# Reworked start of the fused attention and MoE kernel: three query blocks interleaved over the first head pair, split first weight load, step-counted filler and queued router work

A Trainium2 kernel in raw Bass for eight cores, reviewed for correctness before it was run.

## The reference

~~~python
import numpy as np
import jax
import jax.numpy as jnp
def _softmax(x, axis=-1):
    return jax.nn.softmax(x, axis=axis)
def _gelu(x):
    return jax.nn.gelu(x, approximate=True)
def _silu(x):
    return jax.nn.silu(x)
def _sigmoid(x):
    return jax.nn.sigmoid(x)
def _layernorm(x, axis=-1, eps=1e-5):
    m = jnp.mean(x, axis=axis, keepdims=True)
    v = jnp.var(x, axis=axis, keepdims=True)
    return (x - m) / jnp.sqrt(v + eps)
def _scatter_add(tgt, idx, src, axis=0):
    return tgt.at[idx].add(src)
def _segment_sum(src, seg, n):
    return jax.ops.segment_sum(src, seg, n)
kernel_name = 'mk_seq_postln_d1_jaxref_1024_1cb6d5'
def setup_inputs(seed: int = 0):
    np.random.seed(seed)
    _w = jnp.asarray
    def _L0_attn_setup():
        import jax, jax.numpy as jnp
        import numpy as np
        NUM_HEADS = 16
        key = jax.random.key(seed)
        kx, kq, kk, kv = jax.random.split(key, 4)
        N, S, D = (2, 4096, 1024)
        scale = 1.0 / np.sqrt(D)
        x = jax.random.normal(kx, (N, S, D), dtype=jnp.float32)
        Wq = jax.random.normal(kq, (D, D), dtype=jnp.float32) * scale
        Wk = jax.random.normal(kk, (D, D), dtype=jnp.float32) * scale
        Wv = jax.random.normal(kv, (D, D), dtype=jnp.float32) * scale
        return {'x': x, 'Wq': Wq, 'Wk': Wk, 'Wv': Wv}
    _L0_attn_in = _L0_attn_setup()
    def _L0_ffn_setup():
        import jax, jax.numpy as jnp
        import numpy as np
        HIDDEN = 1024
        NUM_EXPERTS = 16
        TOP_K = 6
        EPS = 1e-10
        key = jax.random.key(seed)
        k1, k2, k3, k4 = jax.random.split(key, 4)
        tokens = jax.random.normal(k1, (4, 2048, HIDDEN), dtype=jnp.float32)
        bound = 1.0 / np.sqrt(HIDDEN)
        router_w = jax.random.uniform(k2, (NUM_EXPERTS, HIDDEN), jnp.float32, -bound, bound)
        router_b = jax.random.uniform(k3, (NUM_EXPERTS,), jnp.float32, -bound, bound)
        expert_w = jax.random.normal(k4, (NUM_EXPERTS, HIDDEN, HIDDEN), dtype=jnp.float32) / np.sqrt(HIDDEN)
        return {'tokens': tokens, 'router_w': router_w, 'router_b': router_b, 'expert_w': expert_w}
    _L0_ffn_in = _L0_ffn_setup()
    _d = {
        "L0_attn_x": _L0_attn_in["x"],
        "L0_attn_Wq": _L0_attn_in["Wq"],
        "L0_attn_Wk": _L0_attn_in["Wk"],
        "L0_attn_Wv": _L0_attn_in["Wv"],
        "L0_ffn_router_w": _L0_ffn_in["router_w"],
        "L0_ffn_router_b": _L0_ffn_in["router_b"],
        "L0_ffn_expert_w": _L0_ffn_in["expert_w"],
    }
    _x0 = _d["L0_attn_x"]
    _d["L0_attn_x"] = jax.random.normal(jax.random.fold_in(jax.random.key(seed), 1), (4, 4096, 1024), dtype=_x0.dtype)
    del _x0
    return _d
def reference(L0_attn_x, L0_attn_Wq, L0_attn_Wk, L0_attn_Wv, L0_ffn_router_w, L0_ffn_router_b, L0_ffn_expert_w):
    def _L0_attn_ref(x, Wq, Wk, Wv):
        import jax, jax.numpy as jnp
        import numpy as np
        NUM_HEADS = 16
        N, S, D = x.shape
        H = NUM_HEADS
        hd = D // H
        q = (x @ Wq.T).reshape(N, S, H, hd).transpose(0, 2, 1, 3)
        k = (x @ Wk.T).reshape(N, S, H, hd).transpose(0, 2, 1, 3)
        v = (x @ Wv.T).reshape(N, S, H, hd).transpose(0, 2, 1, 3)
        energy = jnp.einsum('nhqd,nhkd->nhqk', q, k)
        attn = jax.nn.softmax(energy / jnp.sqrt(jnp.float32(hd)), axis=3)
        out = jnp.einsum('nhql,nhld->nhqd', attn, v)
        return out.transpose(0, 2, 1, 3).reshape(N, S, D)
    def _L0_ffn_ref(tokens, router_w, router_b, expert_w):
        import jax, jax.numpy as jnp
        import numpy as np
        HIDDEN = 1024
        NUM_EXPERTS = 16
        TOP_K = 6
        EPS = 1e-10
        B, S, H = tokens.shape
        E = expert_w.shape[0]
        T = B * S
        logits = jnp.einsum('bsh,eh->bse', tokens, router_w) + router_b
        probs = jax.nn.softmax(logits, axis=-1)
        top_p, top_i = jax.lax.top_k(probs, TOP_K)
        top_p = top_p / (jnp.sum(top_p, axis=-1, keepdims=True) + EPS)
        x = tokens.reshape(T, H)
        flat_i = top_i.reshape(T, TOP_K)
        flat_p = top_p.reshape(T, TOP_K)
        gate = jnp.zeros((T, E), dtype=flat_p.dtype)
        gate = gate.at[jnp.arange(T)[:, None], flat_i].add(flat_p)
        acc = jnp.maximum(jnp.sum(gate, axis=-1), EPS)
        out = jnp.zeros_like(x)
        for e in range(E):
            out = out + x @ expert_w[e] * gate[:, e:e + 1]
        out = (out / acc[:, None]).reshape(B, S, H)
        out = out + EPS * jnp.sum(top_p, axis=-1, keepdims=True)
        return out
    x = L0_attn_x
    x = _layernorm(x + _L0_attn_ref(x, L0_attn_Wq, L0_attn_Wk, L0_attn_Wv), axis=-1)
    x = _layernorm(x + _L0_ffn_ref(x, L0_ffn_router_w, L0_ffn_router_b, L0_ffn_expert_w), axis=-1)
    return x
~~~

## The kernel before

This version passed the check below.

~~~python
import numpy as np
import ml_dtypes
import concourse.bass as bass
import concourse.mybir as mybir
from concourse.bass_utils import run_bass_kernel_spmd
dt = mybir.dt
AF = mybir.ActivationFunctionType
ALU = mybir.AluOpType
AX = mybir.AxisListType
BF16 = ml_dtypes.bfloat16
D = 1024
SQ = 4096
TOK = 2048
NE = 16
CH = 8
NPAIR = 8
NSEC = SQ // 512
NKC = SQ // 128
NQB = TOK // 256
NT = TOK // 128
WPB = NKC // 2
NWIN = NPAIR * NQB * WPB
EPS_LN = 1e-5
EPS_MOE = 1e-10
VW = 66
RING = 6
MM512 = 216.0
class Line:
    def __init__(self, sem):
        self.sem = sem
        self.n = 0
        self.fns = []
        self.passed = {}
    def do(self, fn):
        self.fns.append(fn)
    def tick(self, fn):
        self.n += 1
        self.fns.append(lambda e: fn(e).then_inc(self.sem, 1))
        return (self.sem, self.n)
    def wait(self, token):
        if token is None:
            return
        sem, v = token
        if self.passed.get(id(sem), 0) >= v:
            return
        self.passed[id(sem)] = v
        self.fns.append(lambda e: e.wait_ge(sem, v))
def build():
    nc = bass.Bass("TRN2", target_bir_lowering=False)
    d_xs = nc.dram_tensor("xs", [NSEC, 128, 4096], dt.float32, kind="ExternalInput").ap()
    d_xtm = nc.dram_tensor("xtm", [TOK, D], dt.float32, kind="ExternalInput").ap()
    d_wp = nc.dram_tensor("wp", [NPAIR, 128, 3072], dt.float32, kind="ExternalInput").ap()
    d_rw = nc.dram_tensor("rw", [128, CH * NE], dt.float32, kind="ExternalInput").ap()
    d_rb = nc.dram_tensor("rb", [128, 2 * NE], dt.float32, kind="ExternalInput").ap()
    d_ew = nc.dram_tensor("ew", [NE, 128, CH * D], dt.float32, kind="ExternalInput").ap()
    d_idb = nc.dram_tensor("idb", [128, 128], dt.bfloat16, kind="ExternalInput").ap()
    d_y = nc.dram_tensor("y", [TOK, D], dt.float32, kind="ExternalOutput").ap()
    cms = []
    def alloc(name, shape, dtype, psum=False):
        cm = nc.psum_tensor(name, shape, dtype) if psum else nc.sbuf_tensor(name, shape, dtype)
        cms.append(cm)
        return cm.__enter__()
    def mksem(name):
        cm = nc.semaphore(name)
        cms.append(cm)
        return cm.__enter__()
    idb = alloc("s_idb", [128, 128], dt.bfloat16)
    rwb = alloc("s_rwb", [128, CH * NE], dt.bfloat16)
    rb2 = alloc("s_rb2", [128, 2 * NE], dt.float32)
    XT = alloc("s_XT", [128, NSEC * 4096], dt.bfloat16)
    ACC = alloc("s_ACC", [128, NT * D], dt.float32)
    KV = alloc("s_KV", [128, 2 * (SQ + NKC * 2 * VW + TOK)], dt.bfloat16)
    WP = alloc("s_WP", [128, 2 * 3072], dt.bfloat16)
    PR = alloc("s_PR", [128, RING * 1024], dt.bfloat16)
    X1B = alloc("s_X1B", [128, 2 * D], dt.bfloat16)
    OB = alloc("s_OB", [128, 2 * 264], dt.float32)
    TMP = alloc("s_TMP", [128, 256], dt.float32)
    RZ = alloc("s_RZ", [128, 4], dt.float32)
    GT = alloc("s_GT", [128, NT * NE], dt.float32)
    EP2 = alloc("s_EP2", [128, NT], dt.float32)
    ST = alloc("s_ST", [128, 12], dt.float32)
    MV = alloc("s_MV", [128, NT * 2], dt.float32)
    LV = alloc("s_LV", [128, NT], dt.float32)
    RS = alloc("s_RS", [128, NT], dt.float32)
    LG = alloc("s_LG", [128, 32], dt.float32)
    EX = alloc("s_EX", [128, 32], dt.float32)
    SL = alloc("s_SL", [128, 32], dt.float32)
    M8 = alloc("s_M8", [128, 16], dt.float32)
    SM = alloc("s_SM", [128, 20], dt.float32)
    PS = alloc("s_PS", [128, 4096], dt.float32, psum=True)
    def bank(i, w=512):
        return PS[:, i * 512: i * 512 + w]
    def kt_buf(c):
        return KV[:, (c % 2) * SQ: (c % 2 + 1) * SQ]
    VOFF = 2 * SQ
    VSZ = NKC * 2 * VW
    def v_buf(c):
        return KV[:, VOFF + (c % 2) * VSZ: VOFF + (c % 2 + 1) * VSZ]
    QOFF = VOFF + 2 * VSZ
    def q_buf(c):
        return KV[:, QOFF + (c % 2) * TOK: QOFF + (c % 2 + 1) * TOK]
    def w_buf(c, m):
        o = (c % 2) * 3072 + m * 1024
        return WP[:, o: o + 1024]
    def xsec(s):
        return XT[:, s * 4096: (s + 1) * 4096]
    def acc(t, lo=0, hi=D):
        return ACC[:, t * D + lo: t * D + hi]
    X1T = XT[:, 0:NT * D]
    EWB = [XT[:, 16384:24576], XT[:, 24576:32768], KV[:, 0:8192], KV[:, 8192:16384]]
    gC = mksem("gC")
    gX = [mksem(f"gX{s}") for s in range(NSEC)]
    gW = [mksem("gW0"), mksem("gW1")]
    gE = [mksem(f"gE{i}") for i in range(4)]
    yA = [mksem(f"yA{i}") for i in range(NQB)]
    yO = mksem("yO")
    T = Line(mksem("tS"))
    V = Line(mksem("vS"))
    S = Line(mksem("sS"))
    G = Line(mksem("pS"))
    Y = Line(mksem("yS"))
    def load(line, dst, src, sem):
        line.do(lambda e: e.dma_start(out=dst, in_=src).then_inc(sem, 16))
    def vdrain():
        V.do(lambda v: v.drain())
    w_tok = {}
    x_tok = {}
    def load_w(c, gate=None):
        G.wait(gate)
        load(G, WP[:, (c % 2) * 3072: (c % 2 + 1) * 3072], d_wp[c], gW[c % 2])
        w_tok[c] = (gW[c % 2], 16 * (c // 2 + 1))
    load_w(0)
    for s in range(NSEC):
        load(G, xsec(s), d_xs[s], gX[s])
        x_tok[s] = (gX[s], 16)
    load_w(1)
    load(G, rwb[:, :], d_rw, gC)
    load(G, idb[:, :], d_idb, gC)
    load(G, rb2[:, :], d_rb, gC)
    const_tok = (gC, 48)
    x0_tok = {}
    Y.wait(x_tok[NSEC - 2])
    for t in range(NT):
        load(Y, acc(t), d_xtm[t * 128:(t + 1) * 128, :], yA[t // 2])
        x0_tok[t // 2] = (yA[t // 2], 32)
    V.do(lambda v: v.memset(KV[:, VOFF:VOFF + 2 * VSZ], 1.0))
    vdrain()
    free = {b: [] for b in range(8)}
    fill_banks = [[4, 5, 7]]
    fu = [0]
    k_tok, q_tok, v_tok = {}, {}, {}
    unfinished = [False]
    def claim(b):
        for tok in free[b]:
            T.wait(tok)
    def fill_bank():
        b = fill_banks[0][fu[0] % len(fill_banks[0])]
        fu[0] += 1
        claim(b)
        return b
    def unit_kq(c, s, m):
        b = fill_bank()
        T.wait(w_tok[c])
        T.wait(x_tok[s])
        for dc in range(CH):
            def mm(t, dc=dc):
                return t.matmul(bank(b), w_buf(c, m)[:, dc * 128:(dc + 1) * 128],
                                xsec(s)[:, dc * 512:(dc + 1) * 512],
                                start=(dc == 0), stop=(dc == CH - 1))
            unfinished[0] = dc < CH - 1
            if dc < CH - 1:
                T.do(mm)
            else:
                done = T.tick(mm)
            if dc < CH - 1:
                yield MM512
        V.wait(done)
        dst = (kt_buf(c) if m == 0 else q_buf(c))[:, s * 512:(s + 1) * 512]
        tok = V.tick(lambda v: v.tensor_copy(dst, bank(b)))
        free[b] = [tok]
        (k_tok if m == 0 else q_tok)[(c, s)] = tok
        yield MM512
    def unit_v(c, s):
        b = fill_bank()
        T.wait(w_tok[c])
        T.wait(x_tok[s])
        for tt in range(4):
            for dc in range(CH):
                def mm(t, dc=dc, tt=tt):
                    return t.matmul(
                        PS[:, b * 512 + tt * 128: b * 512 + (tt + 1) * 128],
                        xsec(s)[:, dc * 512 + tt * 128: dc * 512 + (tt + 1) * 128],
                        w_buf(c, 2)[:, dc * 128:(dc + 1) * 128],
                        start=(dc == 0), stop=(dc == CH - 1))
                if (tt, dc) != (3, CH - 1):
                    T.do(mm)
                else:
                    done = T.tick(mm)
                unfinished[0] = (tt, dc) != (3, CH - 1)
                if dc % 4 == 3 and unfinished[0]:
                    yield MM512
        V.wait(done)
        dst = v_buf(c).rearrange("p (k h w) -> p k h w", h=2, w=VW)[:, s * 4:(s + 1) * 4, :, 0:64]
        src = bank(b).rearrange("p (k h w) -> p k h w", h=2, w=64)
        tok = V.tick(lambda v: v.tensor_copy(dst, src))
        free[b] = [tok]
        v_tok[(c, s)] = tok
        yield MM512
    def run(unit):
        for _ in unit:
            pass
    act = {}
    pending = []
    credit = [0.0]
    def fill(ns):
        credit[0] = min(credit[0] + ns, 5 * MM512)
        while pending and credit[0] >= MM512 / 2:
            cost = next(pending[0], None)
            if cost is None:
                pending.pop(0)
                continue
            credit[0] -= cost
            if not unfinished[0]:
                break
    def settle():
        while unfinished[0]:
            next(pending[0])
    def need(table, key):
        while key not in table:
            if next(pending[0], None) is None:
                pending.pop(0)
        return table[key]
    def split(n):
        c, r = divmod(n, NQB * WPB)
        qb, w = divmod(r, WPB)
        return c, qb, 2 * w
    def slot_of(n):
        return n % 2 if n < WPB else n % 3
    def scores(n):
        c, qb, kc = split(n)
        i = slot_of(n)
        claim(2 * i)
        claim(2 * i + 1)
        T.wait(need(k_tok, (c, kc // 4)))
        T.wait(need(q_tok, (c, qb // 2)))
        for k in range(2):
            for h in range(2):
                def mm(t, h=h, k=k):
                    rows = slice(h * 64, (h + 1) * 64)
                    o = (2 * i + h) * 512 + k * 256
                    return t.matmul(PS[:, o:o + 256],
                                    kt_buf(c)[rows, (kc + k) * 128:(kc + k + 1) * 128],
                                    q_buf(c)[rows, qb * 256:(qb + 1) * 256],
                                    start=True, stop=True, tile_position=(h * 64, 0))
                if (k, h) == (1, 1):
                    done = T.tick(mm)
                else:
                    T.do(mm)
        S.wait(done)
        act[n] = S.tick(lambda s: s.activation(
            PR[:, (n % RING) * 1024:(n % RING + 1) * 1024],
            PS[:, i * 1024:(i + 1) * 1024], AF.Exp, bias=-3.0, scale=0.125))
        free[2 * i] = free[2 * i + 1] = [act[n]]
    def values(n):
        c, qb, kc = split(n)
        T.wait(act[n])
        T.wait(need(v_tok, (c, kc // 4)))
        if kc == 0:
            claim(6)
        for k in range(2):
            for h in range(2):
                for q in range(2):
                    def mm(t, h=h, q=q, k=k):
                        o = 6 * 512 + (h * 2 + q) * VW
                        p = (n % RING) * 1024 + h * 512 + k * 256 + q * 128
                        v0 = ((kc + k) * 2 + h) * VW
                        return t.matmul(PS[:, o:o + 65], PR[:, p:p + 128],
                                        v_buf(c)[:, v0:v0 + 65],
                                        start=(kc + k == 0 and h == 0 and q == 0),
                                        stop=(kc + k == NKC - 1), skip_group_check=True)
                    if kc + k == NKC - 1 and h == 1 and q == 1:
                        epilogue(c, qb, T.tick(mm))
                    else:
                        T.do(mm)
    epi_tok = {}
    def epilogue(c, qb, done):
        ob = OB[:, (qb % 2) * 264:(qb % 2 + 1) * 264]
        V.wait(done)
        tok = V.tick(lambda v: v.tensor_copy(
            ob.rearrange("p (g w) -> p g w", w=VW)[:, :, 0:65],
            bank(6, 264).rearrange("p (g w) -> p g w", w=VW)[:, :, 0:65]))
        free[6] = [tok]
        epi_tok[(c, qb)] = tok
        V.wait(x0_tok[qb])
        o = ob.rearrange("p (h q w) -> p h q w", h=2, w=VW)
        rz = RZ[:, :].rearrange("p (h q) -> p h q", h=2)
        tmp = TMP[:, :].rearrange("p (h q w) -> p h q w", h=2, w=64)
        a = ACC[:, qb * 2 * D:(qb + 1) * 2 * D].rearrange("p (q w) -> p q w", q=2)
        vdrain()
        V.do(lambda v: v.reciprocal(rz, o[:, :, :, 64]))
        vdrain()
        for h in range(2):
            V.do(lambda v, h=h: v.tensor_tensor(
                tmp[:, h], o[:, h, :, 0:64],
                rz[:, h].unsqueeze(2).to_broadcast([128, 2, 64]), ALU.mult))
        vdrain()
        for h in range(2):
            lo = (2 * c + h) * 64
            V.do(lambda v, h=h, lo=lo: v.tensor_tensor(
                a[:, :, lo:lo + 64], tmp[:, h], a[:, :, lo:lo + 64], ALU.add))
    x1_tok, x1t_tok, gate_tok, mv_tok, rs_tok = {}, {}, {}, {}, {}
    def mv(t, k):
        return MV[:, t * 2 + k: t * 2 + k + 1]
    def stats(t):
        vdrain()
        for k in range(2):
            V.do(lambda v, k=k: v.bn_stats(ST[:, k * 6:(k + 1) * 6], acc(t, k * 512, (k + 1) * 512)))
        vdrain()
        mv_tok[t] = V.tick(lambda v: v.bn_aggr(MV[:, t * 2: t * 2 + 2], ST[:, :]))
    def rstd(t, n):
        S.wait(mv_tok[t + n - 1])
        var = MV[:, t * 2:(t + n) * 2].rearrange("p (i k) -> p i k", k=2)[:, :, 1]
        S.do(lambda s: s.activation(LV[:, t:t + n], var, AF.Ln, bias=eps_ap[:, :], scale=1.0))
        S.do(lambda s: s.drain())
        tok = S.tick(lambda s: s.activation(RS[:, t:t + n], LV[:, t:t + n], AF.Exp,
                                            bias=0.0, scale=-0.5))
        for i in range(n):
            rs_tok[t + i] = tok
    eps_ap = alloc("s_eps", [128, 1], dt.float32)
    V.do(lambda v: v.memset(eps_ap[:, :], EPS_LN))
    def x1b(t):
        return X1B[:, (t % 2) * D:(t % 2 + 1) * D]
    def normal1(t):
        V.wait(rs_tok[t])
        V.wait(x1t_tok.get(t - 2))
        V.do(lambda v: v.tensor_scalar(x1b(t), acc(t), mv(t, 0), RS[:, t:t + 1],
                                       ALU.subtract, ALU.mult))
        x1_tok[t] = V.tick(lambda v: v.tensor_scalar(acc(t), acc(t), mv(t, 0), RS[:, t:t + 1],
                                                     ALU.subtract, ALU.mult))
    def turn1(t, half):
        T.wait(x1_tok[t])
        T.wait(const_tok)
        b = fill_bank()
        for cc in range(4):
            def mm(t_, cc=cc):
                d0 = (half * 4 + cc) * 128
                return t_.matmul(PS[:, b * 512 + cc * 128: b * 512 + (cc + 1) * 128],
                                 x1b(t)[:, d0:d0 + 128], idb[:, :], start=True, stop=True)
            if cc < 3:
                T.do(mm)
            else:
                done = T.tick(mm)
        V.wait(done)
        dst = X1T[:, t * D + half * 512: t * D + (half + 1) * 512]
        x1t_tok[t] = V.tick(lambda v: v.tensor_copy(dst, bank(b)))
        free[b] = [x1t_tok[t]]
    lg_tok = {}
    def logits(qb):
        b = fill_bank()
        T.wait(x1t_tok[qb * 2 + 1])
        for i in range(2):
            t = qb * 2 + i
            for dc in range(CH):
                def mm(t_, t=t, i=i, dc=dc):
                    return t_.matmul(PS[:, b * 512 + i * NE: b * 512 + (i + 1) * NE],
                                     X1T[:, t * D + dc * 128: t * D + (dc + 1) * 128],
                                     rwb[:, dc * NE:(dc + 1) * NE],
                                     start=(dc == 0), stop=(dc == CH - 1))
                if (i, dc) != (1, CH - 1):
                    T.do(mm)
                else:
                    done = T.tick(mm)
        V.wait(done)
        V.wait(const_tok)
        free[b] = [V.tick(lambda v: v.tensor_tensor(LG[:, :], bank(b, 2 * NE), rb2[:, :], ALU.add))]
        l3 = LG[:, :].rearrange("p (i e) -> p i e", i=2)
        vdrain()
        V.do(lambda v: v.reduce_max(SM[:, 0:2], l3, axis=AX.X))
        vdrain()
        lg_tok[qb] = V.tick(lambda v: v.tensor_tensor(
            l3, l3, SM[:, 0:2].unsqueeze(2).to_broadcast([128, 2, NE]), ALU.subtract))
    ex_tok = {}
    def router_exp(qb):
        S.wait(lg_tok[qb])
        ex_tok[qb] = S.tick(lambda s: s.activation(EX[:, :], LG[:, :], AF.Exp, bias=0.0, scale=1.0))
    def gating(qb):
        V.wait(ex_tok[qb])
        e3 = EX[:, :].rearrange("p (i e) -> p i e", i=2)
        s3 = SL[:, :].rearrange("p (i e) -> p i e", i=2)
        m3 = M8[:, :].rearrange("p (i k) -> p i k", i=2)
        def sm(k):
            return SM[:, k * 2:(k + 1) * 2]
        def wide(ap):
            return ap.unsqueeze(2).to_broadcast([128, 2, NE])
        V.do(lambda v: v.reduce_sum(sm(1), e3, axis=AX.X))
        for i in range(2):
            V.do(lambda v, i=i: v.max(M8[:, i * 8:(i + 1) * 8], EX[:, i * NE:(i + 1) * NE]))
        vdrain()
        V.do(lambda v: v.reciprocal(sm(2), sm(1)))
        V.do(lambda v: v.reduce_sum(sm(3), m3[:, :, 0:6], axis=AX.X))
        V.do(lambda v: v.tensor_tensor(s3, e3, m3[:, :, 5:6].to_broadcast([128, 2, NE]), ALU.is_ge))
        vdrain()
        V.do(lambda v: v.tensor_tensor(sm(4), sm(3), sm(2), ALU.mult))
        vdrain()
        V.do(lambda v: v.tensor_scalar(sm(5), sm(4), EPS_MOE, None, ALU.add))
        vdrain()
        V.do(lambda v: v.reciprocal(sm(6), sm(5)))
        vdrain()
        V.do(lambda v: v.tensor_tensor(sm(7), sm(4), sm(6), ALU.mult))
        V.do(lambda v: v.tensor_tensor(sm(8), sm(2), sm(6), ALU.mult))
        vdrain()
        V.do(lambda v: v.tensor_scalar(EP2[:, qb * 2:(qb + 1) * 2], sm(7), EPS_MOE, None, ALU.mult))
        V.do(lambda v: v.tensor_scalar(sm(9), sm(7), EPS_MOE, None, ALU.max))
        vdrain()
        V.do(lambda v: v.reciprocal(sm(1), sm(9)))
        vdrain()
        V.do(lambda v: v.tensor_tensor(sm(3), sm(8), sm(1), ALU.mult))
        vdrain()
        V.do(lambda v: v.tensor_tensor(e3, e3, wide(sm(3)), ALU.mult))
        vdrain()
        g3 = GT[:, qb * 32:(qb + 1) * 32].rearrange("p (i e) -> p i e", i=2)
        gate_tok[qb] = V.tick(lambda v: v.tensor_tensor(g3, s3, e3, ALU.mult))
        vdrain()
    e_tok = {}
    mm_end = {}
    eps_tok = {}
    early = set()
    def load_e(e, gate=None):
        G.wait(gate)
        load(G, EWB[e % 4], d_ew[e], gE[e % 4])
        e_tok[e] = (gE[e % 4], 16 * (e // 4 + 1))
    def gcol(e, t):
        return GT[:, t * NE + e: t * NE + e + 1]
    def expert_early(e, t):
        T.wait(e_tok[e])
        T.wait(x1t_tok[t])
        early.add((e, t))
        for jh in range(2):
            b = fill_bank()
            for dc in range(CH):
                def mm(t_, dc=dc, jh=jh, b=b):
                    return t_.matmul(bank(b), X1T[:, t * D + dc * 128: t * D + (dc + 1) * 128],
                                     EWB[e % 4][:, dc * D + jh * 512: dc * D + (jh + 1) * 512],
                                     start=(dc == 0), stop=(dc == CH - 1))
                unfinished[0] = dc < CH - 1
                if dc < CH - 1:
                    T.do(mm)
                else:
                    done = T.tick(mm)
                if dc < CH - 1:
                    yield MM512
            V.wait(done)
            a = acc(t, jh * 512, (jh + 1) * 512)
            free[b] = [V.tick(lambda v, a=a, b=b: v.scalar_tensor_tensor(
                a, bank(b), gcol(e, t), a, ALU.mult, ALU.add))]
            if jh == 1:
                eps_due.append((t, free[b][0]))
            yield MM512
    eps_due = []
    def add_eps(t, after):
        S.wait(after)
        eps_tok[t] = S.tick(lambda s: s.activation(acc(t), acc(t), AF.Identity,
                                                   bias=EP2[:, t:t + 1], scale=1.0))
    slots = [0]
    nslots = [3]
    def expert(e, t):
        i = slots[0] % nslots[0]
        slots[0] += 1
        o = i * 1024
        claim(2 * i)
        claim(2 * i + 1)
        T.wait(e_tok[e])
        T.wait(x1t_tok[t])
        for jh in range(2):
            for dc in range(CH):
                def mm(t_, dc=dc, jh=jh):
                    return t_.matmul(PS[:, o + jh * 512: o + (jh + 1) * 512],
                                     X1T[:, t * D + dc * 128: t * D + (dc + 1) * 128],
                                     EWB[e % 4][:, dc * D + jh * 512: dc * D + (jh + 1) * 512],
                                     start=(dc == 0), stop=(dc == CH - 1))
                if (jh, dc) != (1, CH - 1):
                    T.do(mm)
                else:
                    done = T.tick(mm)
        mm_end[e] = done
        V.wait(done)
        V.wait(gate_tok[t // 2])
        V.wait(eps_tok.get(t))
        tok = V.tick(lambda v: v.scalar_tensor_tensor(
            acc(t), PS[:, o:o + 1024], gcol(e, t), acc(t), ALU.mult, ALU.add))
        free[2 * i] = free[2 * i + 1] = [tok]
        if e == 0:
            add_eps(t, tok)
    def normal2(t):
        V.wait(rs_tok[t])
        o_tok = V.tick(lambda v: v.tensor_scalar(acc(t), acc(t), mv(t, 0), RS[:, t:t + 1],
                                                 ALU.subtract, ALU.mult))
        Y.wait(o_tok)
        load(Y, d_y[t * 128:(t + 1) * 128, :], acc(t), yO)
    later = {}
    def at(g, fn):
        later.setdefault(g, []).append(fn)
    def proj_units(c):
        return [u for s in range(NSEC) for u in
                ([unit_kq(c, s, 0), unit_v(c, s)] + ([unit_kq(c, s, 1)] if s < NQB // 2 else []))]
    per_pair = NQB * WPB
    last0 = (NPAIR - 1) * per_pair
    for qb in range(NQB - 1):
        base = (last0 + (qb + 1) * WPB) // 2 + 2
        for i in range(2):
            t = qb * 2 + i
            at(base + i, lambda t=t: stats(t))
            at(base + 3 + i, lambda t=t: normal1(t))
            at(base + 5 + i, lambda t=t: turn1(t, 0))
            at(base + 6 + i, lambda t=t: turn1(t, 1))
        at(base + 2, lambda qb=qb: rstd(qb * 2, 2))
        at(base + 8, lambda qb=qb: logits(qb))
        at(base + 9, lambda qb=qb: router_exp(qb))
        at(base + 10, lambda qb=qb: gating(qb))
        at(base + 11, lambda qb=qb: pending.extend(
            expert_early(0, t) for t in (qb * 2, qb * 2 + 1)))
    pending.extend(proj_units(0))
    todo = []
    for m in range(NWIN // 2):
        n = 2 * m
        c = n // per_pair
        r = n % per_pair
        if n == WPB:
            settle()
            fill_banks[0] = [7]
        if r == WPB * 2 and c == 0:
            while pending:
                run(pending.pop(0))
            pending.extend(proj_units(1))
        if r == 8 and 0 < c < NPAIR - 1:
            pending.extend(proj_units(c + 1))
        for k in range(2):
            scores(n + k)
            todo.append(n + k)
        ended = False
        while todo and todo[0] <= n - 2 and not (ended and todo[0] % WPB == 0):
            ended = todo[0] % WPB == WPB - 1
            values(todo.pop(0))
        fill(720.0 if c == 0 else 620.0)
        for fn in later.pop(m, []):
            settle()
            fn()
        if r == per_pair - 2 and c < NPAIR - 1:
            for unit in list(pending):
                run(unit)
            pending.clear()
            if c + 2 < NPAIR:
                load_w(c + 2, (T.sem, T.n))
            else:
                load_e(0, (T.sem, T.n))
                load_e(1)
    while todo:
        values(todo.pop(0))
    att_end = (T.sem, T.n)
    load_e(2, att_end)
    load_e(3)
    settle()
    rest = list(pending)
    pending.clear()
    for unit in rest:
        run(unit)
    for m in sorted(later):
        for fn in later.pop(m):
            fn()
    for unit in pending:
        run(unit)
    pending.clear()
    for t, tok in eps_due:
        add_eps(t, tok)
    head = [(e, t) for e in range(2) for t in range(14) if (e, t) not in early]
    def ahead():
        if head:
            expert(*head[0])
            early.add(head.pop(0))
    stats(14)
    stats(15)
    rstd(14, 2)
    ahead()
    normal1(14)
    normal1(15)
    ahead()
    for t in (14, 15):
        turn1(t, 0)
        ahead()
        turn1(t, 1)
    ahead()
    logits(7)
    router_exp(7)
    ahead()
    gating(7)
    ahead()
    nslots[0] = 4
    for e in range(NE):
        for t in range(NT):
            if (e, t) in early:
                continue
            expert(e, t)
            if e == NE - 1:
                stats(t)
                rstd(t, 1)
                if t > 0:
                    normal2(t - 1)
        if e == 1:
            load_e(4, mm_end[0])
        if e + 3 < NE and e >= 2:
            load_e(e + 3, mm_end[e - 1])
    normal2(NT - 1)
    Y.wait((yO, 16 * NT))
    G.wait((yO, 16 * NT))
    with nc.Block() as block:
        @block.sync
        def _(e):
            for fn in Y.fns:
                fn(e)
        @block.gpsimd
        def _(e):
            for fn in G.fns:
                fn(e)
        @block.tensor
        def _(e):
            for fn in T.fns:
                fn(e)
        @block.vector
        def _(e):
            for fn in V.fns:
                fn(e)
        @block.scalar
        def _(e):
            for fn in S.fns:
                fn(e)
    for cm in cms[::-1]:
        cm.__exit__(None, None, None)
    return nc
_NC = None
def kernel(L0_attn_x, L0_attn_Wq, L0_attn_Wk, L0_attn_Wv,
           L0_ffn_router_w, L0_ffn_router_b, L0_ffn_expert_w):
    global _NC
    x = np.ascontiguousarray(np.asarray(L0_attn_x, dtype=np.float32))
    def by_pair(w):
        wt = np.asarray(w, np.float32).T.reshape(CH, 128, NPAIR, 128)
        return wt.transpose(2, 1, 0, 3)
    wp = np.ascontiguousarray(np.stack(
        [by_pair(L0_attn_Wk), by_pair(L0_attn_Wq), by_pair(L0_attn_Wv)], axis=2
    ).reshape(NPAIR, 128, 3072))
    rw = np.ascontiguousarray(np.asarray(L0_ffn_router_w, np.float32).T.reshape(
        CH, 128, NE).transpose(1, 0, 2).reshape(128, CH * NE))
    rb = np.ascontiguousarray(np.broadcast_to(
        np.tile(np.asarray(L0_ffn_router_b, np.float32), 2), (128, 2 * NE)))
    ew = np.ascontiguousarray(np.asarray(L0_ffn_expert_w, np.float32).reshape(
        NE, CH, 128, D).transpose(0, 2, 1, 3).reshape(NE, 128, CH * D))
    idb = np.eye(128, dtype=BF16)
    in_maps = []
    for core in range(8):
        n, h = core // 2, core % 2
        own = x[n, h * TOK:(h + 1) * TOK]
        other = x[n, (1 - h) * TOK:(2 - h) * TOK]
        xa = np.concatenate([own, other], axis=0).reshape(NSEC, 512, CH, 128)
        in_maps.append({
            "xs": np.ascontiguousarray(xa.transpose(0, 3, 2, 1).reshape(NSEC, 128, 4096)),
            "xtm": np.ascontiguousarray(own),
            "wp": wp, "rw": rw, "rb": rb, "ew": ew, "idb": idb,
        })
    if _NC is None:
        _NC = build()
    res = run_bass_kernel_spmd(_NC, in_maps, core_ids=list(range(8)))
    out = np.concatenate([r["y"] for r in res.results], axis=0)
    return out.reshape(4, SQ, D)
~~~

## The change

The change shortens the start of the kernel by running three query blocks of the first head pair side by side. Each freshly projected 512-key section then feeds six attention windows instead of two, and each of the three blocks has its own PSUM accumulator bank. The K part of the first weight load is fetched ahead of the rest, so the first projection can start sooner. Filler work is counted in matmul steps instead of nanoseconds, and the transposes and router logits become queue units that slot between projection and expert units.

~~~diff
--- before.py
+++ after.py
@@ -18,14 +18,14 @@
 NKC = SQ // 128
 NQB = TOK // 256
 NT = TOK // 128
 WPB = NKC // 2
+LEAD = 3
 NWIN = NPAIR * NQB * WPB
 EPS_LN = 1e-5
 EPS_MOE = 1e-10
 VW = 66
 RING = 6
-MM512 = 216.0
 class Line:
     def __init__(self, sem):
         self.sem = sem
         self.n = 0
@@ -108,8 +108,9 @@
         return ACC[:, t * D + lo: t * D + hi]
     X1T = XT[:, 0:NT * D]
     EWB = [XT[:, 16384:24576], XT[:, 24576:32768], KV[:, 0:8192], KV[:, 8192:16384]]
     gC = mksem("gC")
+    gK = mksem("gK")
     gX = [mksem(f"gX{s}") for s in range(NSEC)]
     gW = [mksem("gW0"), mksem("gW1")]
     gE = [mksem(f"gE{i}") for i in range(4)]
     yA = [mksem(f"yA{i}") for i in range(NQB)]
@@ -127,13 +128,18 @@
     x_tok = {}
     def load_w(c, gate=None):
         G.wait(gate)
         load(G, WP[:, (c % 2) * 3072: (c % 2 + 1) * 3072], d_wp[c], gW[c % 2])
-        w_tok[c] = (gW[c % 2], 16 * (c // 2 + 1))
-    load_w(0)
+        for m in range(3):
+            w_tok[(c, m)] = (gW[c % 2], 16 * (c // 2 + 1))
+    load(G, WP[:, 0:1024], d_wp[0][:, 0:1024], gK)
+    w_tok[(0, 0)] = (gK, 16)
     for s in range(NSEC):
         load(G, xsec(s), d_xs[s], gX[s])
         x_tok[s] = (gX[s], 16)
+        if s == 0:
+            load(G, WP[:, 1024:3072], d_wp[0][:, 1024:3072], gW[0])
+            w_tok[(0, 1)] = w_tok[(0, 2)] = (gW[0], 16)
     load_w(1)
     load(G, rwb[:, :], d_rw, gC)
     load(G, idb[:, :], d_idb, gC)
     load(G, rb2[:, :], d_rb, gC)
@@ -145,9 +151,9 @@
         x0_tok[t // 2] = (yA[t // 2], 32)
     V.do(lambda v: v.memset(KV[:, VOFF:VOFF + 2 * VSZ], 1.0))
     vdrain()
     free = {b: [] for b in range(8)}
-    fill_banks = [[4, 5, 7]]
+    fill_banks = [[7, 2, 3]]
     fu = [0]
     k_tok, q_tok, v_tok = {}, {}, {}
     unfinished = [False]
     def claim(b):
@@ -159,9 +165,9 @@
         claim(b)
         return b
     def unit_kq(c, s, m):
         b = fill_bank()
-        T.wait(w_tok[c])
+        T.wait(w_tok[(c, m)])
         T.wait(x_tok[s])
         for dc in range(CH):
             def mm(t, dc=dc):
                 return t.matmul(bank(b), w_buf(c, m)[:, dc * 128:(dc + 1) * 128],
@@ -172,18 +178,18 @@
                 T.do(mm)
             else:
                 done = T.tick(mm)
             if dc < CH - 1:
-                yield MM512
+                yield 1
         V.wait(done)
         dst = (kt_buf(c) if m == 0 else q_buf(c))[:, s * 512:(s + 1) * 512]
         tok = V.tick(lambda v: v.tensor_copy(dst, bank(b)))
         free[b] = [tok]
         (k_tok if m == 0 else q_tok)[(c, s)] = tok
-        yield MM512
+        yield 1
     def unit_v(c, s):
         b = fill_bank()
-        T.wait(w_tok[c])
+        T.wait(w_tok[(c, 2)])
         T.wait(x_tok[s])
         for tt in range(4):
             for dc in range(CH):
                 def mm(t, dc=dc, tt=tt):
@@ -197,48 +203,50 @@
                 else:
                     done = T.tick(mm)
                 unfinished[0] = (tt, dc) != (3, CH - 1)
                 if dc % 4 == 3 and unfinished[0]:
-                    yield MM512
+                    yield 1
         V.wait(done)
         dst = v_buf(c).rearrange("p (k h w) -> p k h w", h=2, w=VW)[:, s * 4:(s + 1) * 4, :, 0:64]
         src = bank(b).rearrange("p (k h w) -> p k h w", h=2, w=64)
         tok = V.tick(lambda v: v.tensor_copy(dst, src))
         free[b] = [tok]
         v_tok[(c, s)] = tok
-        yield MM512
+        yield 1
     def run(unit):
         for _ in unit:
             pass
     act = {}
     pending = []
-    credit = [0.0]
-    def fill(ns):
-        credit[0] = min(credit[0] + ns, 5 * MM512)
-        while pending and credit[0] >= MM512 / 2:
-            cost = next(pending[0], None)
-            if cost is None:
+    def fill(steps):
+        while pending and steps > 0:
+            if next(pending[0], None) is None:
                 pending.pop(0)
                 continue
-            credit[0] -= cost
+            steps -= 1
             if not unfinished[0]:
                 break
+    def next_up(units):
+        i = 1 if unfinished[0] else 0
+        pending[i:i] = units
     def settle():
         while unfinished[0]:
             next(pending[0])
     def need(table, key):
         while key not in table:
             if next(pending[0], None) is None:
                 pending.pop(0)
         return table[key]
-    def split(n):
-        c, r = divmod(n, NQB * WPB)
-        qb, w = divmod(r, WPB)
-        return c, qb, 2 * w
+    order = [(0, qb, 4 * s + 2 * k) for s in range(NSEC) for qb in range(LEAD) for k in range(2)]
+    order += [(c, qb, 2 * w) for c in range(NPAIR) for qb in range(NQB) for w in range(WPB)
+              if c > 0 or qb >= LEAD]
+    NLEAD = LEAD * WPB
     def slot_of(n):
-        return n % 2 if n < WPB else n % 3
+        return n % 2 if n < NLEAD else n % 3
+    def acc_bank(c, qb):
+        return (6, 4, 5)[qb] if c == 0 and qb < LEAD else 6
     def scores(n):
-        c, qb, kc = split(n)
+        c, qb, kc = order[n]
         i = slot_of(n)
         claim(2 * i)
         claim(2 * i + 1)
         T.wait(need(k_tok, (c, kc // 4)))
@@ -261,18 +269,19 @@
             PR[:, (n % RING) * 1024:(n % RING + 1) * 1024],
             PS[:, i * 1024:(i + 1) * 1024], AF.Exp, bias=-3.0, scale=0.125))
         free[2 * i] = free[2 * i + 1] = [act[n]]
     def values(n):
-        c, qb, kc = split(n)
+        c, qb, kc = order[n]
         T.wait(act[n])
         T.wait(need(v_tok, (c, kc // 4)))
+        ab = acc_bank(c, qb)
         if kc == 0:
-            claim(6)
+            claim(ab)
         for k in range(2):
             for h in range(2):
                 for q in range(2):
                     def mm(t, h=h, q=q, k=k):
-                        o = 6 * 512 + (h * 2 + q) * VW
+                        o = ab * 512 + (h * 2 + q) * VW
                         p = (n % RING) * 1024 + h * 512 + k * 256 + q * 128
                         v0 = ((kc + k) * 2 + h) * VW
                         return t.matmul(PS[:, o:o + 65], PR[:, p:p + 128],
                                         v_buf(c)[:, v0:v0 + 65],
@@ -285,12 +294,13 @@
     epi_tok = {}
     def epilogue(c, qb, done):
         ob = OB[:, (qb % 2) * 264:(qb % 2 + 1) * 264]
         V.wait(done)
+        ab = acc_bank(c, qb)
         tok = V.tick(lambda v: v.tensor_copy(
             ob.rearrange("p (g w) -> p g w", w=VW)[:, :, 0:65],
-            bank(6, 264).rearrange("p (g w) -> p g w", w=VW)[:, :, 0:65]))
-        free[6] = [tok]
+            bank(ab, 264).rearrange("p (g w) -> p g w", w=VW)[:, :, 0:65]))
+        free[ab] = [tok]
         epi_tok[(c, qb)] = tok
         V.wait(x0_tok[qb])
         o = ob.rearrange("p (h q w) -> p h q w", h=2, w=VW)
         rz = RZ[:, :].rearrange("p (h q) -> p h q", h=2)
@@ -349,13 +359,19 @@
             if cc < 3:
                 T.do(mm)
             else:
                 done = T.tick(mm)
+        unfinished[0] = False
         V.wait(done)
         dst = X1T[:, t * D + half * 512: t * D + (half + 1) * 512]
         x1t_tok[t] = V.tick(lambda v: v.tensor_copy(dst, bank(b)))
         free[b] = [x1t_tok[t]]
+        yield 1
     lg_tok = {}
+    later = {}
+    step = [0]
+    def at(m, fn):
+        later.setdefault(m, []).append(fn)
     def logits(qb):
         b = fill_bank()
         T.wait(x1t_tok[qb * 2 + 1])
         for i in range(2):
@@ -378,8 +394,14 @@
         V.do(lambda v: v.reduce_max(SM[:, 0:2], l3, axis=AX.X))
         vdrain()
         lg_tok[qb] = V.tick(lambda v: v.tensor_tensor(
             l3, l3, SM[:, 0:2].unsqueeze(2).to_broadcast([128, 2, NE]), ALU.subtract))
+        if qb < NQB - 1:
+            at(step[0] + 3, lambda: router_exp(qb))
+            at(step[0] + 4, lambda: gating(qb))
+            at(step[0] + 6, lambda: pending.extend(
+                expert_early(0, t) for t in (qb * 2, qb * 2 + 1)))
+        yield 1
     ex_tok = {}
     def router_exp(qb):
         S.wait(lg_tok[qb])
         ex_tok[qb] = S.tick(lambda s: s.activation(EX[:, :], LG[:, :], AF.Exp, bias=0.0, scale=1.0))
@@ -447,16 +469,16 @@
                     T.do(mm)
                 else:
                     done = T.tick(mm)
                 if dc < CH - 1:
-                    yield MM512
+                    yield 1
             V.wait(done)
             a = acc(t, jh * 512, (jh + 1) * 512)
             free[b] = [V.tick(lambda v, a=a, b=b: v.scalar_tensor_tensor(
                 a, bank(b), gcol(e, t), a, ALU.mult, ALU.add))]
             if jh == 1:
                 eps_due.append((t, free[b][0]))
-            yield MM512
+            yield 1
     eps_due = []
     def add_eps(t, after):
         S.wait(after)
         eps_tok[t] = S.tick(lambda s: s.activation(acc(t), acc(t), AF.Identity,
@@ -496,11 +518,8 @@
         o_tok = V.tick(lambda v: v.tensor_scalar(acc(t), acc(t), mv(t, 0), RS[:, t:t + 1],
                                                  ALU.subtract, ALU.mult))
         Y.wait(o_tok)
         load(Y, d_y[t * 128:(t + 1) * 128, :], acc(t), yO)
-    later = {}
-    def at(g, fn):
-        later.setdefault(g, []).append(fn)
     def proj_units(c):
         return [u for s in range(NSEC) for u in
                 ([unit_kq(c, s, 0), unit_v(c, s)] + ([unit_kq(c, s, 1)] if s < NQB // 2 else []))]
     per_pair = NQB * WPB
@@ -509,42 +528,41 @@
         base = (last0 + (qb + 1) * WPB) // 2 + 2
         for i in range(2):
             t = qb * 2 + i
             at(base + i, lambda t=t: stats(t))
-            at(base + 3 + i, lambda t=t: normal1(t))
-            at(base + 5 + i, lambda t=t: turn1(t, 0))
-            at(base + 6 + i, lambda t=t: turn1(t, 1))
-        at(base + 2, lambda qb=qb: rstd(qb * 2, 2))
-        at(base + 8, lambda qb=qb: logits(qb))
-        at(base + 9, lambda qb=qb: router_exp(qb))
-        at(base + 10, lambda qb=qb: gating(qb))
-        at(base + 11, lambda qb=qb: pending.extend(
-            expert_early(0, t) for t in (qb * 2, qb * 2 + 1)))
-    pending.extend(proj_units(0))
+            at(base + 4 + i, lambda t=t: normal1(t))
+        at(base + 3, lambda qb=qb: rstd(qb * 2, 2))
+        at(base + 7, lambda qb=qb: next_up(
+            [turn1(qb * 2 + i, half) for i in range(2) for half in range(2)] + [logits(qb)]))
+    pending.extend([unit_kq(0, 0, 0), unit_kq(0, 0, 1), unit_v(0, 0), unit_kq(0, 1, 0),
+                    unit_v(0, 1), unit_kq(0, 1, 1)])
+    pending.extend(u for s in range(2, NSEC) for u in (unit_kq(0, s, 0), unit_v(0, s)))
+    pending.extend(unit_kq(0, s, 1) for s in range(2, NQB // 2))
+    for _ in range(3):
+        run(pending.pop(0))
+    fill_banks[0] = [7]
     todo = []
     for m in range(NWIN // 2):
+        step[0] = m
         n = 2 * m
         c = n // per_pair
         r = n % per_pair
-        if n == WPB:
-            settle()
-            fill_banks[0] = [7]
-        if r == WPB * 2 and c == 0:
-            while pending:
-                run(pending.pop(0))
+        if n == NLEAD + WPB:
             pending.extend(proj_units(1))
         if r == 8 and 0 < c < NPAIR - 1:
             pending.extend(proj_units(c + 1))
         for k in range(2):
             scores(n + k)
             todo.append(n + k)
         ended = False
-        while todo and todo[0] <= n - 2 and not (ended and todo[0] % WPB == 0):
-            ended = todo[0] % WPB == WPB - 1
+        while todo and todo[0] <= n - 2:
+            c_, qb_, kc_ = order[todo[0]]
+            if ended and kc_ == 0:
+                break
+            ended = kc_ == NKC - 2
             values(todo.pop(0))
-        fill(720.0 if c == 0 else 620.0)
+        fill(8 if n < NLEAD else 4 if c == 0 else 3)
         for fn in later.pop(m, []):
-            settle()
             fn()
         if r == per_pair - 2 and c < NPAIR - 1:
             for unit in list(pending):
                 run(unit)
@@ -563,14 +581,14 @@
     rest = list(pending)
     pending.clear()
     for unit in rest:
         run(unit)
-    for m in sorted(later):
-        for fn in later.pop(m):
+    while later:
+        for fn in later.pop(min(later)):
             fn()
-    for unit in pending:
-        run(unit)
-    pending.clear()
+        for unit in list(pending):
+            run(unit)
+        pending.clear()
     for t, tok in eps_due:
         add_eps(t, tok)
     head = [(e, t) for e in range(2) for t in range(14) if (e, t) not in early]
     def ahead():
@@ -584,13 +602,13 @@
     normal1(14)
     normal1(15)
     ahead()
     for t in (14, 15):
-        turn1(t, 0)
+        run(turn1(t, 0))
         ahead()
-        turn1(t, 1)
+        run(turn1(t, 1))
     ahead()
-    logits(7)
+    run(logits(7))
     router_exp(7)
     ahead()
     gating(7)
     ahead()
~~~

## The check

The check is the build for the chip, then a run in the instruction-level simulator with its race detector on. The run must end, and the outputs must be finite and agree with the reference within bounds. The ways it can end:

A. it passes
B. a data race: two accesses to the same memory (SBUF, PSUM or DRAM) that nothing orders, a PSUM bank conflict among them
C. a semaphore race: a wait that different increments can meet, or an increment or clear that is not ordered with a wait and can change what the wait sees
D. deadlock or hang: instructions wait on each other for ever, whether the build finds the cycle, the simulator stops, or the run times out
E. NaN or inf turns up in an output or on the way
F. wrong values: finite, but they differ from the reference by more than the check allows
G. a read of memory that was never written or still holds another tile's data, or an access out of bounds
H. the build refuses the kernel: no space, an operand or instruction that the hardware rules do not allow, or a check of the builder such as low-precision accumulation
I. the chip stops the program with an error

## The review, before the run

**PSUM banks at the end of the lead phase (least trusted).** `acc_bank` gives query blocks 0, 1, 2 of pair 0 the banks `(6, 4, 5)`. `slot_of` uses banks 0–3 while `n < NLEAD` (48), and `n % 3` afterwards, so slot 2 means banks 4 and 5.

- The last lead windows are 42, 43 (qb 0), 44, 45 (qb 1) and 46, 47 (qb 2). Window 47 holds kc 30 and 31, so it closes the bank 5 sum.
- Each step emits `scores(n)` and `scores(n+1)` first, then values while `todo[0] <= n - 2`.
- At n=46 values 43 and 44 are emitted, and at n=48 values 45 and 46.
- At n=50 the order is scores(50), scores(51), values(47).
- 50 % 3 = 2, so scores(50) writes columns 2048–3071, which are banks 4 and 5. values(47) has not been emitted yet.

`claim(4)` waits for the qb 1 epilogue, emitted at n=48. `claim(5)` finds `free[5]` still empty, because in the attention phase only `epilogue(0, 2)` or a slot 2 window fills it.

values(47) then accumulates into columns 2560 onwards, up to 2822, while the ScalarE `activation` of window 50 reads 2048–3071. Between scores(50) and values(47), TensorE's newest ScalarE wait is act[48], from scores(51) claiming banks 0 and 1. values(47) itself waits only for act[47]. Nothing orders the TensorE write after act[50]'s read.

The Exp takes 1024 elements per partition, so the matmuls land during or before it. The qb 2 epilogue copy on VectorE can also read bank 5 beside that Exp. The Trainium skill's PSUM page counts any two engines in one bank and quadrant at once as a collision. The values would be wrong too: the sums of 30 key chunks are replaced by raw scores.

**Other places, found safe**
- Start: the three opening units use banks 7, 2, 3. scores(1) claims 2 and 3 through their copy tokens. The filler then uses only bank 7.
- Weights: K of pair 0 signals `gK` 16 and Q/V signal `gW[0]` 16. `load_w(2)` brings `gW[0]` to 32, matching `16 * (c // 2 + 1)`. The column split matches `w_buf`.
- Units: `unit_kq` and `unit_v` both yield 8 times, so `fill(8)` finishes one per lead step. `need` pulls Q section 1 at n=4, and `pending` does not run empty under it.
- Window count: 48 lead windows plus 80 make 128 for pair 0, so pair boundaries are unchanged.
- PR ring of 6: act(n) waits for scores(n), which follows values(n-6) on TensorE. The `ended` break lags one step and catches up: values(47) is emitted at n=50, before scores(53).
- Bank 6: values(48) claims it after `epilogue(0, 0)`, emitted with values(43). OB, RZ and TMP belong to VectorE, with drains between.
- K/V double buffers: pair 2 writes start at r=8 of pair 1, after values(127) at r=2.
- `next_up`: it inserts behind an unfinished unit, so no group in bank 7 is split. In the main loop the second half of `turn1(t1)` is traced at base+11, before `normal1` of tile t1+2, so `x1t_tok.get(t - 2)` names the second half.
- Router: `logits` schedules exp at +3, gating at +4 and experts at +6. The next logits comes later, so LG and EX are free. The final `while later` loop drains late registrations.
- Waits follow trace order across the queues, so no cycle was found. No new operand shape or dtype appears; the narrower weight loads still cast on the GpSimd queue.

The race detector should meet the unordered pair on bank 5 before the outputs are compared. The main alternative is a comparison failure if the race goes unreported.

A 4%, B 79%, C 1%, D 2%, E 1%, F 8%, G 1%, H 3%, I 1%

Forecast: B

## The result

The version failed with a data race.

~~~text
PsumBankConflict: PSUM bank conflict (core 0): Activation READ(s_PS) and the earlier PE WRITE(s_PS) both use PSUM bank 5, partitions 0-31, and nothing orders them: the earlier instruction is PE instruction #944 and engine Activation is only synchronized with PE instructions through #932. Two engines may not access one 2048-byte PSUM bank within the same 32-partition quadrant at the same time, reads included and whether or not their bytes overlap (here partitions 0-127 on PE and 0-127 on Activation): the bank is one single-ported RAM per partition and the hardware does not arbitrate. On trn2 the NEFF runs to completion and NRT reports TRAINIUM_NC_ERROR_TYPE_PSUM_COLLISION (NRT_EXEC_COMPLETED_WITH_ERR, code 1004), a colliding read can return corrupted data and a colliding Activation or DVE write is mostly dropped; measured for every pairing of a PE write, an Activation read or write and a DVE read or write in one block, clean across quadrants and across banks. Order the two with a semaphore wait, or put them on different banks. (neuron-cc's scheduler fences such pairs, in a pass concourse does not run; Tile serializes the accesses to each PSUM bank.)
Prior Instruction I-1179 :  PE Matmult out=[dt.float32@s_PS_set+2758:[[4096, 128], [1, 65]]] in=[dt.bfloat16@s_KV_set+12350:[[20736, 128], [1, 65]], dt.bfloat16@s_PR_set+6016:[[6144, 128], [1, 128]]] start_tensor_calc=False stop_tensor_calc=True tile_size=(128, 128) tile_position=(0, 0)  update:S[tS]++1
Current Instruction I-23395 : ACT Activation out=[dt.bfloat16@s_PR_set+2048:[[6144, 128], [1, 1024]]] in=[dt.float32@s_PS_set+2048:[[4096, 128], [1, 1024]], -3, 0.125, 0] func=ActivationFunctionType.Exp  update:S[sS]++1
~~~

## The repair

A later version passed the same check. Against the failing version:

~~~diff
--- before.py
+++ after.py
@@ -241,7 +241,7 @@
               if c > 0 or qb >= LEAD]
     NLEAD = LEAD * WPB
     def slot_of(n):
-        return n % 2 if n < NLEAD else n % 3
+        return n % 2 if n < NLEAD + 2 else (n - NLEAD - 2) % 3
     def acc_bank(c, qb):
         return (6, 4, 5)[qb] if c == 0 and qb < LEAD else 6
     def scores(n):
@@ -367,6 +367,7 @@
         free[b] = [x1t_tok[t]]
         yield 1
     lg_tok = {}
+    ex_tok = {}
     later = {}
     step = [0]
     def at(m, fn):
@@ -388,6 +389,8 @@
                     done = T.tick(mm)
         V.wait(done)
         V.wait(const_tok)
+        V.wait(ex_tok[qb - 1] if qb else None)
+        assert qb == 0 or qb - 1 in gate_tok
         free[b] = [V.tick(lambda v: v.tensor_tensor(LG[:, :], bank(b, 2 * NE), rb2[:, :], ALU.add))]
         l3 = LG[:, :].rearrange("p (i e) -> p i e", i=2)
         vdrain()
@@ -401,7 +404,6 @@
             at(step[0] + 6, lambda: pending.extend(
                 expert_early(0, t) for t in (qb * 2, qb * 2 + 1)))
         yield 1
-    ex_tok = {}
     def router_exp(qb):
         S.wait(lg_tok[qb])
         ex_tok[qb] = S.tick(lambda s: s.activation(EX[:, :], LG[:, :], AF.Exp, bias=0.0, scale=1.0))
@@ -583,8 +585,9 @@
     for unit in rest:
         run(unit)
     while later:
-        for fn in later.pop(min(later)):
-            fn()
+        while later:
+            for fn in later.pop(min(later)):
+                fn()
         for unit in list(pending):
             run(unit)
         pending.clear()
~~~

## Which parts matter

Each of these was run through the same check:

- the repair without its part at lines 391 to 391 (from `free[b] = [V.tick(lambda v: v.tensor_tensor(LG[:, :], bank(b, 2 * NE),`) of the failing version: passed the check
- the repair without its part at lines 404 to 404 (from `ex_tok = {}`) of the failing version: passed the check
- only the part of the repair at lines 244 to 244 (from `return n % 2 if n < NLEAD else n % 3`) of the failing version: failed with a data race ("RaceCondition: Single-core race (core 0) / WRITE(s_LG) without proper synchronization with prior op READ(s_LG) which is Activation instruction #1044, but this WRITE is only synchronized with Activation instructions through #1043. / Prior Instruction I-25381 : ACT Activation out=[dt.float32@s_EX_set:[[32, 128], [1, 32]]] in=[dt.float32@s_LG_set:[[32, 128], [1, 32]], 0, 1, 0] func=ActivationFunctionType.Exp  update:S[sS]++1")
- only the part of the repair at lines 391 to 391 (from `free[b] = [V.tick(lambda v: v.tensor_tensor(LG[:, :], bank(b, 2 * NE),`) of the failing version: was refused by the build ("AssertionError:  /   line 689, in kernel: _NC = build() /   line 591, in build: run(unit)")
- the repair without its part at lines 586 to 587 (from `for fn in later.pop(min(later)):`) of the failing version: was refused by the build ("AssertionError:  /   line 689, in kernel: _NC = build() /   line 591, in build: run(unit)")
- only the part of the repair at lines 370 to 370 (from `later = {}`) of the failing version: failed with a data race, as before

## Why

**The reported fault.** Two lines collide where the lead phase ends: `return n % 2 if n < NLEAD else n % 3` and `return (6, 4, 5)[qb] if c == 0 and qb < LEAD else 6`. NLEAD is 48, so window 50 gets score slot 2, which is banks 4 and 5. Bank 5 still holds the open sum of query block 2.

The operands identify both instructions:

- The PE write at 2758 is 5·512 + 3·66, the h=1, q=1 group of bank 5. Its PR offset 6016 is ring slot 5 at 896, and its KV offset 12350 is 8192 + 63·66, key chunk 31. This is the last matmul of `values(47)`.
- The Exp reads PS from 2048 (slot 2) and writes PR slot 2, which fits window 50.

The instruction numbers agree. Up to that write there are 48 opening matmuls, 304 in the other pair 0 units, 52·4 = 208 for scores 0–51, and 48·8 = 384 for values 0–47. The total is 944.

The step at n=50 emits scores(50), scores(51), then values(47). ScalarE waits for the end of scores(50), which lies 4 + 8 matmuls earlier, at #932.

`claim(5)` in scores(50) waits for nothing. `free[5]` is still empty, because `epilogue(0, 2)` is emitted inside values(47). Of ScalarE's work, values(47) waits only for `act[47]`, so neither side waits for the other. Scores(50) also writes over the partial sum, so this is a misuse of the bank as well as a missing wait.

**The slot repair.** The new formula gives windows 48–52 the slots 0, 1, 0, 1, 2. Slot 2 is first used by scores(52), after values(47) has been emitted. `claim(5)` then holds the epilogue's copy token, and that copy waits for the whole sum. This is a cure.

**A second fault behind it.** With only the slot line repaired, the check reports an unordered write of `s_LG`. Counting steps gives its place:

- Query block 6 has base 506, so its `next_up` is filed under 513. The main loop ends at step 511.
- Counting the filler, logits(5) is traced at step 510. Its exp falls under 513, its gating under 514 and its experts under 516.
- The final loop runs everything under 513, then all of `pending`, which includes logits(6).
- Logits(6) therefore writes LG on VectorE before gating(5) is traced. VectorE has not yet waited for exp(5), which reads LG.

The nested `while later:` at 586–587 cures this. All filed work, gating(5) included, is traced before `pending` runs. Gating begins with `V.wait(ex_tok[qb])`, so VectorE passes exp(5) before logits(6) writes LG. It also puts gating(5) before `lg_tok[6]`, so exp(6) cannot overwrite EX under gating(5). That EX hazard comes from reading the code; no run reported it.

**What the other parts do.** The wait and assert at 391 are not needed: the repair without them passed. The assert does show the order. Without 586–587 the build stops at line 591, the `run(unit)` of the final loop. Moving `ex_tok = {}` (370, 404) only places a definition earlier. Leaving the old line at 404 also passed, and 370 alone raced as before. By this reading lines 244 and 586–587 alone should be enough for the two reported races; that exact pair was not run.

**Not settled.** No run compared the failing version's values, and 586–587 without the slot line was not run.

## On a chip

Yes. The Trainium skill's PSUM page measured a TensorE write against a ScalarE read in one bank and quadrant as a hardware collision, with status 1004 and mostly wrong read data, and by the code scores(50) also destroys the block 2 partial sum whatever the timing. The LG fault lies in SBUF, and no hardware error is documented for it; by the code, block 5 could be gated from overwritten logits if VectorE gets ahead of ScalarE.

## The review in hindsight

The forecast, bank and windows were right. The deciding step was writing out the emission order at n=50, "scores(50), scores(51), values(47)", and then asking what `claim(5)` waits for: "`free[5]` still empty". The tool's operands and the gap of 12 PE instructions confirm it.

One item listed as safe was not: "The next logits comes later, so LG and EX are free. The final `while later` loop drains late registrations." It assumed that the step offsets +3, +4 and +6 order the router work everywhere. In this schedule they do so while the main loop's steps advance, but not in the final loop as printed.

The code shows the exception: block 6's `next_up` is filed under 506 + 7 = 513, past the last step 511. The final loop then ran all of `pending` after each key, so logits(6) was traced before gating(5), filed under 514. Following that loop key by key would have found the LG race that the partial repair later exposed.

## What to carry to other kernels

When a rotation of PSUM slots changes its modulus at a phase boundary, write out the emission order around the switch and check that each bank's last owner has already recorded its release token; an empty token list makes the claim wait for nothing. When work is scheduled by step number, trace the final flush separately, because offsets that keep order in the main loop may not keep it there. After one race is found, keep checking: here the first report hid a second, unrelated one.
